# A change to a kernel

A Trainium2 kernel in Tile for eight cores. Each change is traced through the code before it is run; then its result is given, and at the end why.

## The inputs

From the reference program:

~~~python
kernel_name = 'mk_vit_tower_cls_d1_tok_img2048_r4_5ffa75'
~~~

The reference program's inputs, by name, type and shape, before any split over the cores:

~~~text
x: bfloat16 [8, 256, 64, 2]
cls_tok: bfloat16 [1, 1, 512]
L0_tok_log_dt: bfloat16 [256]
L0_tok_B_ri: bfloat16 [256, 64, 2]
L0_tok_inv_A_real: bfloat16 [256, 64]
L0_tok_A_imag: bfloat16 [256, 64]
L0_attn_c_attn_w: bfloat16 [576, 512]
L0_attn_c_attn_b: bfloat16 [576]
L0_attn_c_proj_w: bfloat16 [512, 512]
L0_attn_c_proj_b: bfloat16 [512]
L0_ffn_router_w: bfloat16 [32, 512]
L0_ffn_expert_bias: bfloat16 [32]
L0_ffn_gate_w: bfloat16 [32, 256, 512]
L0_ffn_up_w: bfloat16 [32, 256, 512]
L0_ffn_down_w: bfloat16 [32, 512, 256]
L0_ffn_shared_gate_w: bfloat16 [256, 512]
L0_ffn_shared_up_w: bfloat16 [256, 512]
L0_ffn_shared_down_w: bfloat16 [512, 256]
~~~

## The kernel

This version passes the check below. Parts that the changes do not touch are left out, as marked.

~~~python
import concourse.bass as bass
import concourse.tile as tile
from concourse import mybir
from concourse.libnrt import PhysicalAddress, get_dma_mask_from_physical, logical_to_physical_core_id
from concourse.masks import make_identity
F32 = mybir.dt.float32
BF = mybir.dt.bfloat16
F16 = mybir.dt.float16
I32 = mybir.dt.int32
U32 = mybir.dt.uint32
AF = mybir.ActivationFunctionType
OP = mybir.AluOpType
AX = mybir.AxisListType
GROUPS = [list(range(8))]
ALL = ("core_a", "core_b", "hbm")
MASKV = -30000.0
def input_shard_spec():
    return {
        "x": (None, ALL, None, None),
        "L0_tok_log_dt": (ALL,),
        "L0_tok_B_ri": (ALL, None, None),
        "L0_tok_inv_A_real": (ALL, None),
        "L0_tok_A_imag": (ALL, None),
        "L0_ffn_gate_w": (ALL, None, None),
        "L0_ffn_up_w": (ALL, None, None),
        "L0_ffn_down_w": (ALL, None, None),
    }
def bc(ap, axis, n):
    a = ap.unsqueeze(axis)
    shape = list(a.shape)
    shape[axis] = n
    return a.to_broadcast(shape)
class K:
    pass
class InOrder:
    def __init__(self, tc, eng, last=None):
        self.tc, self.eng, self.last = tc, eng, last
    def __getattr__(self, name):
        def call(*a, **kw):
            i = getattr(self.eng, name)(*a, **kw)
            if self.last is not None:
                self.tc.add_manual_dep(i.ins, self.last.ins.name, mybir.DependencyInfo(
                    mybir.DependencyClass.NoSync, mybir.DependencyReason.DATA), reason="issue order")
            self.last = i
            return i
        return call
def setup(k):
    nc, cp = k.nc, k.cp
    k.ident = cp.tile([128, 128], BF, name="ident")
    make_identity(nc, k.ident[:])
    k.ones = cp.tile([128, 128], BF, name="ones")
    nc.vector.memset(k.ones[:], 1.0)
    k.oned = cp.tile([128, 128], BF, name="oned")
    nc.vector.memset(k.oned[:], 1.0 / 512)
    k.zero = cp.tile([128, 512], BF, name="zero")
    nc.gpsimd.memset(k.zero[:], 0.0)
def masks(k):
    nc, cp = k.nc, k.cp
    G = k.gq
    k.mask_t = cp.tile([128, 128], BF, name="mask_t")
    G.memset(k.mask_t[:], 0.0)
    G.affine_select(out=k.mask_t[:], in_=k.mask_t[:], pattern=[[1, 128]], compare_op=OP.is_ge,
                            fill=MASKV, base=0, channel_multiplier=-1)
    k.mask_q = cp.tile([128, 128], BF, name="mask_q")
    G.memset(k.mask_q[:], 0.0)
    G.affine_select(out=k.mask_q[:], in_=k.mask_q[:], pattern=[[-1, 128]], compare_op=OP.is_ge,
                            fill=MASKV, base=0, channel_multiplier=1)
    k.mq2 = cp.tile([128, 256], BF, name="mq2")
    G.memset(k.mq2[:], 0.0)
    G.affine_select(out=k.mq2[:], in_=k.mq2[:], pattern=[[-1, 256]], compare_op=OP.is_ge,
                            fill=MASKV, base=128, channel_multiplier=1)
    k.mt2 = cp.tile([128, 256], BF, name="mt2")
    G.memset(k.mt2[:], 0.0)
    G.affine_select(out=k.mt2[:], in_=k.mt2[:], pattern=[[1, 256]], compare_op=OP.is_ge,
                            fill=MASKV, base=0, channel_multiplier=-1)
    k.sel = cp.tile([128, 4, 128], BF, name="sel")
    G.memset(k.sel[:], 0.0)
    for j in range(4):
        G.affine_select(out=k.sel[:], in_=k.sel[:], pattern=[[-1, 4], [0, 128]], compare_op=OP.not_equal,
                                fill=1.0, base=-32 * j, channel_multiplier=1)
    k.jm = cp.tile([128, 4], BF, name="jm")
    G.memset(k.jm[:], 1.0)
    G.affine_select(out=k.jm[:], in_=k.jm[:], pattern=[[-32, 4]], compare_op=OP.is_ge,
                            fill=0.0, base=0, channel_multiplier=1)
    G.affine_select(out=k.jm[:], in_=k.jm[:], pattern=[[32, 4]], compare_op=OP.is_ge,
                            fill=0.0, base=31, channel_multiplier=-1)
def transposes(k, pieces, evac, tag="pst", after=None):
    nc = k.nc
    ps = k.pst.tile([128, 1024], BF, name=tag)
    for i, (src, rows, cols) in enumerate(pieces):
        t = nc.tensor.transpose(ps[0:cols, i * 128:i * 128 + rows], src, k.ident[0:rows, 0:rows])
        if after is not None:
            k.tc.add_manual_dep(t.ins, after.ins.name, mybir.DependencyInfo(
                mybir.DependencyClass.NoSync, mybir.DependencyReason.DATA), reason="issue order")
    evac(ps)
def load_weights(k):
    nc, cp, ins = k.nc, k.cp, k.ins
    w = ins["L0_attn_c_attn_w"]
    k.wq_n = k.stg.tile([128, 4, 512], BF, name="wq_n")
    nc.sync.dma_start(out=k.wq_n[:], in_=w[0:512, :].rearrange("(a p) d -> p a d", p=128))
    k.wkv_n = k.stg.tile([64, 512], BF, name="wkv_n")
    nc.sync.dma_start(out=k.wkv_n[:], in_=w[512:576, :])
    k.wp_n = k.stg.tile([128, 4, 512], BF, name="wp_n")
    nc.sync.dma_start(out=k.wp_n[:], in_=ins["L0_attn_c_proj_w"].rearrange("(a p) d -> p a d", p=128))
    k.rw_n = k.stg.tile([32, 512], BF, name="rw_n")
    nc.sync.dma_start(out=k.rw_n[:], in_=ins["L0_ffn_router_w"][:, :])
    b = ins["L0_attn_c_attn_b"]
    k.bias_n = k.stg.tile([20, 128], BF, name="bias_n")
# ... lines 109 to 113 left out
    k.ebias = cp.tile([128, 32], BF, name="ebias")
    nc.sync.dma_start(out=k.ebias[:], in_=ins["L0_ffn_expert_bias"][:].partition_broadcast(128))
    k.g_n, k.u_n, k.d_n = [], [], []
    for e in range(5):
        g = k.stg.tile([128, 2, 512], BF, name=f"g_n{e}")
        u = k.stg.tile([128, 2, 512], BF, name=f"u_n{e}")
        d = k.stg.tile([128, 4, 256], BF, name=f"d_n{e}")
# ... lines 121 to 129 left out
def prep_attn_weights(k):
    nc, cp = k.nc, k.cp
    ident = k.ident
    k.bT = cp.tile([128, 20], F32, name="bT")
    def ev(ps):
        nc.scalar.copy(out=k.bT[:, 0:14], in_=ps[:, 0:14])
    transposes(k, [(k.bias_n[0:14, :], 14, 128)], ev)
    k.wqT = cp.tile([128, 4, 512], BF, name="wqT")
    k.wpT = cp.tile([128, 4, 512], BF, name="wpT")
    for dst, src in ((k.wqT, k.wq_n), (k.wpT, k.wp_n)):
        for kp in range(2):
            def ev(ps, dst=dst, kp=kp):
                nc.scalar.copy(out=dst[:, 2 * kp:2 * kp + 2, :].rearrange("p a m -> p (a m)"), in_=ps[:])
            transposes(k, [(src[:, a, (2 * kp + kk) * 128:(2 * kp + kk + 1) * 128], 128, 128)
                           for kk in range(2) for a in range(4)], ev, ("pst", "pse")[kp])
    k.wk4 = cp.tile([128, 4, 4, 32], BF, name="wk4")
    k.wv4 = cp.tile([128, 4, 4, 32], BF, name="wv4")
    def ev(ps):
        v = ps[:, 0:512].rearrange("p (a m) -> p a m", a=4)
        nc.scalar.copy(out=k.wk4[:], in_=bc(v[:, :, 0:32], 2, 4))
        nc.scalar.copy(out=k.wv4[:], in_=bc(v[:, :, 32:64], 2, 4))
    transposes(k, [(k.wkv_n[:, a * 128:(a + 1) * 128], 64, 128) for a in range(4)], ev)
    k.rwT = cp.tile([128, 4, 33], BF, name="rwT")
    def ev(ps):
        nc.scalar.copy(out=k.rwT[:, :, 0:32], in_=ps[:, 0:512].rearrange("p (a m) -> p a m", a=4)[:, :, 0:32])
    transposes(k, [(k.rw_n[:, a * 128:(a + 1) * 128], 32, 128) for a in range(4)], ev)
    nc.gpsimd.memset(k.rwT[:, :, 32:33], 1.0 / 512)
    k.rws = cp.tile([128, 32], F32, name="rws")
    ps = k.psm.tile([128, 512], F32, name="mm")
    for kt in range(4):
        nc.tensor.matmul(ps[:, 0:32], lhsT=k.ones[:], rhs=k.rwT[:, kt, 0:32], start=(kt == 0), stop=(kt == 3))
    nc.scalar.copy(out=k.rws[:], in_=ps[:, 0:32])
def prep_expert(k, e, after=None):
    nc, cp = k.nc, k.cp
    if e == 0:
        k.gTa = cp.tile([128, 4, 4, 256], BF, name="gTa")
        k.uTa = cp.tile([128, 4, 4, 256], BF, name="uTa")
        k.dTa = cp.tile([128, 4, 2, 512], BF, name="dTa")
    if e < 4:
        gT, uT, dT = k.gTa[:, e], k.uTa[:, e], k.dTa[:, e]
    else:
        gT = cp.tile([128, 4, 256], BF, name="gTs")[:]
        uT = cp.tile([128, 4, 256], BF, name="uTs")[:]
        dT = cp.tile([128, 2, 512], BF, name="dTs")[:]
    for tag, dst, src in (("pst", gT, k.g_n[e]), ("pse", uT, k.u_n[e])):
        def ev(ps, dst=dst):
            nc.scalar.copy(out=dst.rearrange("p a m -> p (a m)"), in_=ps[:])
        transposes(k, [(src[:, a, kt * 128:(kt + 1) * 128], 128, 128)
                       for kt in range(4) for a in range(2)], ev, tag, after)
    def ev(ps):
        nc.scalar.copy(out=dT.rearrange("p a m -> p (a m)"), in_=ps[:])
    transposes(k, [(k.d_n[e][:, a, it * 128:(it + 1) * 128], 128, 128)
                   for it in range(2) for a in range(4)], ev, ("pst", "pse")[e % 2], after)
    return gT, uT, dT
def s4_loads(k):
    nc, ins, sp = k.nc, k.ins, k.s4p
    x = ins["x"]
    xn = sp.tile([128, 2, 128], BF, name="xn")
    pn = sp.tile([128, 128], BF, name="pn")
    nc.vector.memset(pn[:], 0.0)
    dtt = sp.tile([128, 16], BF, name="dtt")
    for hh in range(2):
# ... lines 192 to 199 left out
        for hh in range(2):
# ... lines 201 to 204 left out
def s4(k):
    nc, ins = k.nc, k.ins
    sp = k.s4p
    tc = k.tc
    V, G, A = nc.vector, nc.gpsimd, nc.scalar
    xn, pn, dtt = k.xn, k.pn, k.dtt
    pp = k.pst.tile([128, 1024], BF, name="pst")
    for hh in range(2):
# ... lines 213 to 217 left out
    par = sp.tile([128, 3, 64], F32, name="par")
    V.tensor_copy(out=par[:], in_=pp[:, 0:384].rearrange("p (a m) -> p a m", a=3)[:, :, 0:64])
    px = k.pst.tile([128, 1024], BF, name="pse")
# ... lines 221 to 225 left out
    C = sp.tile([128, 2, 128], F32, name="C")
    V.tensor_copy(out=C[:].rearrange("p r (cc m) -> p (r cc) m", cc=2),
                  in_=px[:, 0:512].rearrange("p (a m) -> p a m", a=4)[:, :, 0:64])
    invA, Aim, Br, Bi = par[:, 0, 0:16], par[:, 0, 16:32], par[:, 1, 32:48], par[:, 2, 32:48]
    t = sp.tile([128, 24, 16], F32, name="t")
    T = lambda i: t[:, i, :]
    dt, ea, u, v, D, rD, one_u, u2, v2, zr, zi = [T(i) for i in range(11)]
    A.activation(out=dt, in_=dtt[:], func=AF.Exp)
    A.activation(out=ea, in_=invA, func=AF.Exp)
    V.scalar_tensor_tensor(out=u, in0=dt, scalar=0.5, in1=ea, op0=OP.mult, op1=OP.mult)
    V.scalar_tensor_tensor(out=v, in0=dt, scalar=0.5, in1=Aim, op0=OP.mult, op1=OP.mult)
    V.tensor_scalar(out=one_u, in0=u, scalar1=1.0, scalar2=None, op0=OP.add)
    V.tensor_mul(out=v2, in0=v, in1=v)
    V.tensor_mul(out=u2, in0=one_u, in1=one_u)
    V.tensor_add(out=D, in0=u2, in1=v2)
    V.reciprocal(out=rD, in_=D)
    a0, a1, a2, a3, a4, a5, a6, a7 = [T(i) for i in range(11, 19)]
    V.tensor_scalar(out=a0, in0=u, scalar1=-1.0, scalar2=1.0, op0=OP.mult, op1=OP.add)
    V.tensor_mul(out=a0, in0=a0, in1=one_u)
    V.tensor_sub(out=a0, in0=a0, in1=v2)
    Q = sp.tile([128, 2, 65, 16], F32, name="Q")
    V.memset(Q[:, 0, 0, :], 1.0)
    V.memset(Q[:, 1, 0, :], 0.0)
    V.tensor_mul(out=Q[:, 0, 1, :], in0=a0, in1=rD)
    V.scalar_tensor_tensor(out=Q[:, 1, 1, :], in0=v, scalar=2.0, in1=rD, op0=OP.mult, op1=OP.mult)
    sc = a1
    V.scalar_tensor_tensor(out=sc, in0=dt, scalar=2.0, in1=rD, op0=OP.mult, op1=OP.mult)
    G.tensor_mul(out=a2, in0=Br, in1=one_u)
    G.tensor_mul(out=a3, in0=Bi, in1=v)
    G.tensor_sub(out=a2, in0=a2, in1=a3)
    G.tensor_mul(out=a4, in0=Br, in1=v)
    G.tensor_mul(out=a5, in0=Bi, in1=one_u)
    G.tensor_add(out=a4, in0=a4, in1=a5)
    G.tensor_mul(out=a2, in0=a2, in1=sc)
    G.tensor_mul(out=a4, in0=a4, in1=sc)
    Ct = sp.tile([128, 2, 8, 16], F32, name="Ct")
    tmp = sp.tile([128, 4, 8, 16], F32, name="ctmp")
# ... lines 263 to 265 left out
    G.tensor_mul(out=tmp[:, 0], in0=Cr, in1=Gr)
    G.tensor_mul(out=tmp[:, 1], in0=Ci, in1=Gi)
    G.tensor_sub(out=Ct[:, 0], in0=tmp[:, 0], in1=tmp[:, 1])
    G.tensor_mul(out=tmp[:, 2], in0=Cr, in1=Gi)
    G.tensor_mul(out=tmp[:, 3], in0=Ci, in1=Gr)
    G.tensor_add(out=Ct[:, 1], in0=tmp[:, 2], in1=tmp[:, 3])
    q1 = sp.tile([128, 4, 32, 16], F32, name="q1")
    def cmul(or_, oi_, ar, ai, br, bi, t4, im=None):
        im = im or V
        im.tensor_mul(out=t4[2], in0=ar, in1=bi)
        im.tensor_mul(out=t4[3], in0=ai, in1=br)
        V.tensor_mul(out=t4[0], in0=ar, in1=br)
        V.tensor_mul(out=t4[1], in0=ai, in1=bi)
        V.tensor_sub(out=or_, in0=t4[0], in1=t4[1])
        V.tensor_add(out=oi_, in0=t4[2], in1=t4[3])
    def level(lv, im=None):
        m = 1 << lv
        cmul(Q[:, 0, m + 1:2 * m + 1], Q[:, 1, m + 1:2 * m + 1], Q[:, 0, 1:m + 1], Q[:, 1, 1:m + 1],
             bc(Q[:, 0, m, :], 1, m), bc(Q[:, 1, m, :], 1, m), [q1[:, i, 0:m] for i in range(4)], im)
    for lv in range(5):
        level(lv)
    V = InOrder(tc, V)
    G = InOrder(tc, G)
    P = sp.tile([128, 2, 8, 16], F32, name="P")
    pq = sp.tile([128, 4, 4, 16], F32, name="pq")
# ... lines 291 to 294 left out
    for m, n in ((1, 1), (2, 2), (4, 3)):
        cmul(P[:, 0, m + 1:m + n + 1], P[:, 1, m + 1:m + n + 1], P[:, 0, 1:n + 1], P[:, 1, 1:n + 1],
             bc(P[:, 0, m, :], 1, n), bc(P[:, 1, m, :], 1, n), [pq[:, i, 0:n] for i in range(4)])
    W = sp.tile([128, 2, 8, 8, 16], F32, name="W")
    wt = sp.tile([128, 4, 8, 8, 16], F32, name="wt")
    cr, ci = bc(Ct[:, 0], 1, 8), bc(Ct[:, 1], 1, 8)
    pr, pi = bc(P[:, 0, 0:8], 2, 8), bc(P[:, 1, 0:8], 2, 8)
    Qa = (Q[:, 0, 1:33], Q[:, 1, 1:33], bc(Q[:, 0, 32, :], 1, 32), bc(Q[:, 1, 32, :], 1, 32))
    G.tensor_mul(out=q1[:, 2], in0=Qa[0], in1=Qa[3])
    G.tensor_mul(out=q1[:, 3], in0=Qa[1], in1=Qa[2])
    G.tensor_mul(out=wt[:, 1], in0=ci, in1=pi)
    V.tensor_mul(out=wt[:, 0], in0=cr, in1=pr)
    V.tensor_mul(out=q1[:, 0], in0=Qa[0], in1=Qa[2])
    V.tensor_mul(out=q1[:, 1], in0=Qa[1], in1=Qa[3])
    V.tensor_sub(out=Q[:, 0, 33:65], in0=q1[:, 0], in1=q1[:, 1])
    V.tensor_sub(out=W[:, 0], in0=wt[:, 0], in1=wt[:, 1])
    G.tensor_mul(out=wt[:, 3], in0=ci, in1=pr)
    V.tensor_add(out=Q[:, 1, 33:65], in0=q1[:, 2], in1=q1[:, 3])
    V.tensor_mul(out=wt[:, 2], in0=cr, in1=pi)
    V.scalar_tensor_tensor(out=W[:, 1], in0=wt[:, 2], scalar=-1.0, in1=wt[:, 3], op0=OP.mult, op1=OP.subtract)
    k.gq = G
    prep_attn_weights(k)
    k.ew = [prep_expert(k, 0)]
    pk = [k.psa.tile([128, 8, 8, 8], F32, name=f"acc{i}") for i in range(2)]
    for r in range(2):
# ... lines 320 to 324 left out
    send = [sp.tile([128, 8, 4, 16], F32, name=f"send{a2}") for a2 in range(2)]
    recv = [sp.tile([128, 8, 4, 16], F32, name=f"recv{hh}") for hh in range(2)]
# ... lines 327 to 330 left out
    with tc.collective(replica_groups=GROUPS, shared_outs=[x[:] for x in recv], sems=1) as cc:
        (rs,) = cc.sems
        inc = 0
        for a2 in range(2):
            for hh in range(2):
                inc += cc.remote_dma_broadcast_einops(
                    recv[hh][64 * a2:64 * a2 + 64].rearrange("p r k h -> p r (k h)"),
                    send[a2][64 * hh:64 * hh + 64].rearrange("p r k h -> p (r k h)"), remote_sem=rs,
                    rearrange="R p (S f) -> S p R f")
        cc.wait_inc(rs, inc, acquire=[x[:] for x in recv])
    k.ew.append(prep_expert(k, 1, last))
    k.gq = InOrder(tc, nc.gpsimd, cc.last_trigger)
    hT = k.ap.tile([128, 4, 257], F32, name="hT")
    hb = k.ap.tile([128, 4, 257], BF, name="hb")
    sq = k.ap.tile([128, 4, 257], BF, name="sq")
    V = nc.vector
    cls = k.bT[:, 10:14].unsqueeze(2)
    V.tensor_copy(out=hT[:, :, 0:1], in_=cls)
    V.tensor_copy(out=hb[:, :, 0:1], in_=cls)
    A.activation(out=sq[:, :, 0:1], in_=cls, func=AF.Square)
    def place(t, hh):
        return t[:, :, 1:257].rearrange("p k (r x h) -> p k r x h", r=8, x=2)[:, :, :, hh, :]
    for hh in range(2):
        rv = recv[hh][:].rearrange("p r k h -> p k r h")
        V.tensor_copy(out=place(hb, hh), in_=rv)
        A.activation(out=place(sq, hh), in_=rv, func=AF.Square)
    for hh in range(2):
        k.hb_done = V.tensor_copy(out=place(hT, hh), in_=recv[hh][:].rearrange("p r k h -> p k r h"))
    masks(k)
    moe_setup(k)
    return hT, hb, sq
def layernorm(k, hT, out, pool, hb, sq, warm=0):
    nc = k.nc
    V, A, G, T = InOrder(k.tc, nc.vector), nc.scalar, nc.gpsimd, nc.tensor
    s1 = k.psa.tile([128, 512], F32, name="acc0")
    s2 = k.psa.tile([128, 512], F32, name="acc1")
    for kt in range(4):
        T.matmul(s1[:, 0:257], lhsT=k.oned[:], rhs=hb[:, kt, :], start=(kt == 0), stop=(kt == 3))
    for kt in range(4):
        last = T.matmul(s2[:, 0:257], lhsT=k.oned[:], rhs=sq[:, kt, :], start=(kt == 0), stop=(kt == 3))
    if warm:
        W = InOrder(k.tc, T, last)
        wm = k.psm.tile([128, 512], F32, name="mm")
        for _ in range(warm):
            W.matmul(wm[:], lhsT=k.ident[:], rhs=k.zero[:], start=True, stop=True)
    m = pool.tile([128, 257], F32, name="ln_m")
    V.tensor_copy(out=m[:], in_=s1[:, 0:257])
    d = pool.tile([128, 4, 257], F32, name="ln_d")
    G.tensor_sub(out=d[:, 2:4], in0=hT[:, 2:4], in1=bc(m[:], 1, 2))
    m2 = pool.tile([128, 257], F32, name="ln_m2")
    V.tensor_mul(out=m2[:], in0=m[:], in1=m[:])
    var = pool.tile([128, 257], F32, name="ln_var")
    V.tensor_sub(out=var[:], in0=s2[:, 0:257], in1=m2[:])
    V.tensor_scalar(out=var[:], in0=var[:], scalar1=0.0, scalar2=1e-5, op0=OP.max, op1=OP.add)
    A.activation(out=var[:], in_=var[:], func=AF.Ln)
    rstd = pool.tile([128, 257], F32, name="ln_rstd")
    A.activation(out=rstd[:], in_=var[:], func=AF.Exp, scale=-0.5)
    V.tensor_sub(out=d[:, 0:2], in0=hT[:, 0:2], in1=bc(m[:], 1, 2))
    for i in (0, 2):
        V.tensor_mul(out=out[:, i:i + 2], in0=d[:, i:i + 2], in1=bc(rstd[:], 1, 2))
    return W.last if warm else last
def attention(k, hT, hb, sq, rT, rb, rl, rq):
    nc = k.nc
    ap = k.ap
    V, G, A, T = nc.vector, nc.gpsimd, nc.scalar, nc.tensor
    SC = 32 ** -0.5
    hn = ap.tile([128, 4, 257], BF, name="hn")
    warm = layernorm(k, hT, hn, ap, hb, sq, warm=4)
    k.ew.append(prep_expert(k, 2, warm))
    qT = ap.tile([128, 4, 257], BF, name="qT")
    k4 = ap.tile([128, 257], BF, name="k4")
    v4 = ap.tile([128, 3, 128], BF, name="v4")
    ps = k.psm.tile([128, 512], F32, name="mm")
    for kt in range(4):
        T.matmul(ps[:, 0:257], lhsT=k.wk4[:, kt].rearrange("p a f -> p (a f)"), rhs=hn[:, kt, :], start=(kt == 0), stop=(kt == 3))
    A.activation(out=k4[:], in_=ps[:, 0:257], func=AF.Identity, bias=k.bT[:, 4:5])
    for m in range(4):
        ps = k.psm.tile([128, 512], F32, name="mm")
        for kt in range(4):
# ... lines 410 to 414 left out
    for i, (p0, n) in enumerate(((0, 128), (128, 128), (256, 1))):
        ps = k.psm.tile([128, 512], F32, name="mm")
        for kt in range(4):
            k.last_proj = T.matmul(ps[0:n, 0:128], lhsT=hn[:, kt, p0:p0 + n], rhs=k.wv4[:, kt].rearrange("p a f -> p (a f)"),
                     start=(kt == 0), stop=(kt == 3))
        V.tensor_copy(out=v4[0:n, i, :], in_=ps[0:n, 0:128])
    qC = ap.tile([128, 4, 4], BF, name="qC")
    V.tensor_mul(out=qC[:], in0=bc(qT[:, :, 256], 2, 4), in1=bc(k.jm[:], 1, 4))
    mx = ap.tile([128, 2, 4, 32], BF, name="mx")
    G.memset(mx[:], 0.0)
    RT = [slice(32 * j, 32 * j + 32) for j in range(4)]
    def bank(shape, mask):
        ps = k.psm.tile(shape, F32, name="mm")
        T.matmul(ps[:], lhsT=k.ident[:], rhs=bc(mask, 1, shape[1]), start=True, stop=False)
        return ps
    for jj in ((0, 1), (2, 3)):
        ps = {j: bank([128, 4, 128], k.mask_q[:]) for j in jj}
        for kt in range(4):
            for j in jj:
                k.last_max = T.matmul(ps[j][:, kt, :], lhsT=qT[RT[j], kt, 0:128], rhs=k4[RT[j], 0:128], start=False,
                                      stop=(kt == 3))
        for j in jj:
            V.reduce_max(out=mx[:, 0, j, 0:4], in_=ps[j][:], axis=AX.X)
    k.ew.append(prep_expert(k, 3, k.last_max))
    for kp in range(2):
        for jj in ((0, 1), (2, 3)):
            ps = {j: bank([128, 2, 256], k.mq2[:]) for j in jj}
            for kk in range(2):
                for j in jj:
                    T.matmul(ps[j][:, kk, :], lhsT=qT[RT[j], 2 * kp + kk, 128:256], rhs=k4[RT[j], 0:256],
                             start=False, stop=(kk == 1))
            for j in jj:
                V.reduce_max(out=mx[:, 1, j, 2 * kp:2 * kp + 2], in_=ps[j][:], axis=AX.X)
    nmT = ap.tile([128, 2, 128], BF, name="nmT")
    pt = k.pst.tile([128, 1024], BF, name="pst")
    for qt in range(2):
        T.transpose(pt[:, qt * 128:(qt + 1) * 128], mx[:, qt].rearrange("p a b -> p (a b)"), k.ident[:])
    V.tensor_scalar(out=nmT[:], in0=pt[:, 0:256].rearrange("p (a b) -> p a b", a=2), scalar1=-1.0, scalar2=None, op0=OP.mult)
    psC = k.psm.tile([128, 512], F32, name="mm")
    T.matmul(psC[0:16, 0:257], lhsT=qC[:].rearrange("p a b -> p (a b)"), rhs=k4[:], start=True, stop=True)
    mxC = ap.tile([16, 4], F32, name="mxC")
    V.reduce_max(out=mxC[:, 0:1], in_=psC[0:16, 0:257], axis=AX.X)
    V.tensor_scalar(out=mxC[:, 1:2], in0=mxC[:, 0:1], scalar1=-SC, scalar2=None, op0=OP.mult)
    eC = ap.tile([16, 257], F32, name="eC")
    A.activation(out=eC[:], in_=psC[0:16, 0:257], func=AF.Exp, bias=mxC[:, 1:2], scale=SC, accum_out=mxC[:, 2:3])
    V.reciprocal(out=mxC[:, 3:4], in_=mxC[:, 2:3])
    pC = ap.tile([16, 257], BF, name="pC")
    V.tensor_scalar(out=pC[:], in0=eC[:], scalar1=mxC[:, 3:4], scalar2=None, op0=OP.mult)
    pCT = ap.tile([128, 3, 16], BF, name="pCT")
    pt = k.pst.tile([128, 1024], BF, name="pst")
    for i, (p0, n) in enumerate(((0, 128), (128, 128), (256, 1))):
        T.transpose(pt[0:n, i * 16:(i + 1) * 16], pC[:, p0:p0 + n], k.ident[0:16, 0:16])
    V.tensor_copy(out=pCT[:, 0:2], in_=pt[:, 0:32].rearrange("p (a b) -> p a b", a=2))
    V.tensor_copy(out=pCT[0:1, 2], in_=pt[0:1, 32:48])
    E0 = [ap.tile([128, 4, 256], BF, name=f"E0_{j}") for j in range(4)]
    E1 = [ap.tile([128, 4, 128], BF, name=f"E1_{j}") for j in range(4)]
    nmf = nmT[:].rearrange("p a b -> p (a b)")
    ctxT = ap.tile([128, 4, 257], BF, name="ctxT")
    def scores0(kp):
        for jj in ((0, 1), (2, 3)):
            ps = {j: bank([128, 2, 256], k.mt2[:]) for j in jj}
            for kk in range(2):
                kt = 2 * kp + kk
                for j in jj:
                    T.matmul(ps[j][:, kk, :], lhsT=k4[RT[j], 0:128], rhs=qT[RT[j], kt, 0:256], start=False, stop=False)
                for j in jj:
                    k.last_score = T.matmul(ps[j][:, kk, :], lhsT=k.sel[RT[j], kt, :], rhs=nmf[RT[j]], start=False,
                                            stop=(kk == 1))
            for j in jj:
                A.activation(out=E0[j][:, 2 * kp:2 * kp + 2, :], in_=ps[j][:], func=AF.Exp, scale=SC)
    def scores1():
        for jj in ((0, 1), (2, 3)):
            ps = {j: bank([128, 4, 128], k.mask_t[:]) for j in jj}
            for kt in range(4):
                for j in jj:
                    T.matmul(ps[j][:, kt, :], lhsT=k4[RT[j], 128:256], rhs=qT[RT[j], kt, 128:256], start=False, stop=False)
                for j in jj:
                    T.matmul(ps[j][:, kt, :], lhsT=k.sel[RT[j], kt, :], rhs=nmT[RT[j], 1, :], start=False, stop=(kt == 3))
            for j in jj:
                A.activation(out=E1[j][:], in_=ps[j][:], func=AF.Exp, scale=SC)
    def context(kp):
        pc = k.psa.tile([128, 2, 256], F32, name="acc0")
        pd = k.psa.tile([128, 2, 256], F32, name="acc1")
# ... lines 498 to 502 left out
        ld = ap.tile([128, 2, 256], F32, name=f"ld{kp}")
        A.activation(out=ld[:], in_=pd[:], func=AF.Ln)
        A.activation(out=ld[:], in_=ld[:], func=AF.Exp, scale=-1.0)
        V.tensor_mul(out=ld[:], in0=pc[:], in1=ld[:])
        V.tensor_scalar(out=ctxT[:, 2 * kp:2 * kp + 2, 0:256], in0=ld[:], scalar1=k.bT[:, 5:6], scalar2=None, op0=OP.add)
# ... lines 508 to 513 left out
    psC = k.psm.tile([128, 512], F32, name="mm")
    for i, n in enumerate((128, 128, 1)):
        T.matmul(psC[:, 0:16], lhsT=v4[0:n, i, :], rhs=pCT[0:n, i, :], start=(i == 0), stop=(i == 2))
    cC = ap.tile([128, 4, 4], F32, name="cC")
    V.tensor_mul(out=cC[:], in0=psC[:, 0:16].rearrange("p (a b) -> p a b", a=4), in1=bc(k.jm[:], 1, 4))
    cC1 = ap.tile([128, 4], F32, name="cC1")
    V.reduce_sum(out=cC1[:], in_=cC[:], axis=AX.X)
    V.tensor_scalar(out=ctxT[:, :, 256], in0=cC1[:], scalar1=k.bT[:, 5:6], scalar2=None, op0=OP.add)
    for m in range(4):
        ps = k.psm.tile([128, 512], F32, name="mm")
        for kt in range(4):
            T.matmul(ps[:, 0:257], lhsT=k.wpT[:, kt, m * 128:(m + 1) * 128], rhs=ctxT[:, kt, :], start=(kt == 0), stop=(kt == 3))
        V.scalar_tensor_tensor(out=rT[:, m, :], in0=ps[:, 0:257], scalar=k.bT[:, 6 + m:7 + m], in1=hT[:, m, :],
                               op0=OP.add, op1=OP.add)
        A.copy(out=rb[:, m, :], in_=rT[:, m, :])
        G.tensor_sub(out=rl[:, m, :], in0=rT[:, m, :], in1=rb[:, m, :])
        A.activation(out=rq[:, m, :], in_=rT[:, m, :], func=AF.Square)
def router(k, pool, rb, rl, rq):
    nc = k.nc
    ap = k.ap
    V, A, T = nc.vector, nc.scalar, nc.tensor
    ps = k.psm.tile([128, 512], F32, name="mm")
    pv = ps[:, 0:102].rearrange("p (a b) -> p a b", a=3)
    for i, (p0, n) in enumerate(((1, 128), (129, 128), (0, 1))):
        for src in (rb, rl):
            for kt in range(4):
                T.matmul(pv[0:n, i, 0:33], lhsT=src[:, kt, p0:p0 + n], rhs=k.rwT[:, kt, :],
                         start=(src is rb and kt == 0), stop=(src is rl and kt == 3))
        for kt in range(4):
            T.matmul(pv[0:n, i, 33:34], lhsT=rq[:, kt, p0:p0 + n], rhs=k.oned[:, 0:1], start=(kt == 0), stop=(kt == 3))
    lr = ap.tile([128, 3, 34], F32, name="lr")
    V.memset(lr[:, 2, :], 0.0)
    V.tensor_copy(out=lr[:, 0:2], in_=pv[:, 0:2])
    V.tensor_copy(out=lr[0:1, 2], in_=pv[0:1, 2])
    st = ap.tile([128, 3], F32, name="st")
    V.tensor_mul(out=st[:], in0=lr[:, :, 32], in1=lr[:, :, 32])
    V.tensor_sub(out=st[:], in0=lr[:, :, 33], in1=st[:])
    V.tensor_scalar(out=st[:], in0=st[:], scalar1=0.0, scalar2=1e-5, op0=OP.max, op1=OP.add)
    A.activation(out=st[:], in_=st[:], func=AF.Ln)
    A.activation(out=st[:], in_=st[:], func=AF.Exp, scale=-0.5)
    lg = ap.tile([128, 3, 32], F32, name="lg")
    V.tensor_mul(out=lg[:], in0=bc(k.rws[:], 1, 3), in1=bc(lr[:, :, 32], 2, 32))
    V.tensor_sub(out=lg[:], in0=lr[:, :, 0:32], in1=lg[:])
    V.tensor_mul(out=lg[:], in0=lg[:], in1=bc(st[:], 2, 32))
    ab = ap.tile([128, 3, 32], F32, name="ab")
    A.activation(out=ab[:], in_=lg[:], func=AF.Abs)
    A.activation(out=ab[:], in_=ab[:], func=AF.Exp, scale=-1.0)
    A.activation(out=ab[:], in_=ab[:], func=AF.Ln, bias=1.0)
    V.scalar_tensor_tensor(out=ab[:], in0=lg[:], scalar=0.0, in1=ab[:], op0=OP.max, op1=OP.add)
    V.tensor_scalar(out=ab[:], in0=ab[:], scalar1=1e-36, scalar2=None, op0=OP.max)
    sc = ap.tile([128, 3, 32], F32, name="sc")
    A.activation(out=sc[:], in_=ab[:], func=AF.Ln)
    A.activation(out=sc[:], in_=sc[:], func=AF.Exp, scale=0.5)
    bi = ap.tile([128, 3, 32], F32, name="bi")
    V.tensor_add(out=bi[:], in0=sc[:], in1=bc(k.ebias[:], 1, 3))
    m8 = ap.tile([128, 3, 8], F32, name="m8")
    p = ap.tile([128, 3, 32], F32, name="p")
    sm = ap.tile([128, 3], F32, name="sm")
    V.memset(sm[:], 1.0)
    for i, n in enumerate((128, 128, 1)):
        V.max(out=m8[0:n, i, :], in_=bi[0:n, i, :])
        V.scalar_tensor_tensor(out=p[0:n, i, :], in0=bi[0:n, i, :], scalar=m8[0:n, i, 3:4], in1=sc[0:n, i, :],
                               op0=OP.is_ge, op1=OP.mult, accum_out=sm[0:n, i:i + 1])
    V.tensor_scalar(out=sm[:], in0=sm[:], scalar1=1e-20, scalar2=None, op0=OP.add)
    V.reciprocal(out=sm[:], in_=sm[:])
    ps_ = pool.tile([128, 8, 3, 4], F32, name="p_send")
    V.memset(ps_[:], 0.0)
    for i, n in enumerate((128, 128, 1)):
        V.tensor_scalar(out=ps_[0:n, :, i, :], in0=p[0:n, i, :].rearrange("p (s e) -> p s e", s=8),
                        scalar1=sm[0:n, i:i + 1], scalar2=None, op0=OP.mult)
    return ps_
def ffn_act(k, pool, gT, uT, rhs_of, n, tag):
    nc = k.nc
    V, A = nc.vector, nc.scalar
    act = pool.tile([128, 2, 512], BF, name=f"act{tag}")
    for it in range(2):
        pg = k.psm.tile([128, 512], F32, name="mm")
        pu = k.psm.tile([128, 512], F32, name="mm")
# ... lines 592 to 594 left out
        g = pool.tile([128, 512], BF, name=f"gc{tag}")
        u = pool.tile([128, 512], BF, name=f"uc{tag}")
# ... lines 597 to 601 left out
NJ = 17
NA = 18
CH = 3
NV = 20
TRASH = 2056
PROWS = 35 * 128
def moe_setup(k):
    nc, cp = k.nc, k.cp
    G = k.gq
    k.xall = nc.dram_tensor("xall", [2056, 512], BF)
    k.part = nc.dram_tensor("part", [PROWS, 512], BF)
    k.tri = cp.tile([128, 128], BF, name="tri")
    G.memset(k.tri[:], 1.0)
    G.affine_select(out=k.tri[:], in_=k.tri[:], pattern=[[1, 128]], compare_op=OP.is_gt, fill=0.0, base=0,
                    channel_multiplier=-1)
    k.rst = cp.tile([128, 4, NJ], F32, name="rst")
    G.memset(k.rst[:], 1.0)
    G.memset(k.rst[:, :, 0:1], 0.0)
    def iota(name, shape, dt, pattern, base=0, cm=0):
        t = cp.tile(shape, dt, name=name)
        G.iota(t[:], pattern=pattern, base=base, channel_multiplier=cm, allow_small_or_imprecise_dtypes=True)
        return t
    k.iob = iota("iob", [128, 128, NJ], F16, [[1, 128], [0, NJ]])
    k.ioa = iota("ioa", [128, NA, NJ], F16, [[1, NA], [0, NJ]])
    k.ids = iota("ids", [128, NJ], F16, [[128, NJ]], cm=1)
    k.trash = iota("trash", [128, NA], F32, [[128, NA]], base=TRASH, cm=1)
    k.ones32 = cp.tile([128, 4], F32, name="ones32")
    G.memset(k.ones32[:], 1.0)
    k.lim = iota("lim", [128, 4, 5], F32, [[0, 4], [128 * CH, 5]], base=128 * CH)
    k.iov = iota("iov", [128, NV, 3], F32, [[1, NV], [0, 3]])
    w = NV * CH + NA
    k.vidx = cp.tile([128, w], U32, name="vidx")
    G.memset(k.vidx[:], 0)
    k.vpw = cp.tile([128, w], F32, name="vpw")
    G.memset(k.vpw[:], 0.0)
    k.vsct = iota("vsct", [128, 5, NA], U32, [[0, 5], [128, NA]], base=TRASH, cm=1)
def build_index(k, mp, prl):
    nc = k.nc
    V, A, G, T = nc.vector, nc.scalar, nc.gpsimd, nc.tensor
    p4 = mp.tile([128, 4, NJ], F32, name="p4")
# ... lines 642 to 645 left out
    mk = mp.tile([128, 4, NJ], BF, name="mk")
    V.tensor_scalar(out=mk[:], in0=p4[:], scalar1=0.0, scalar2=None, op0=OP.is_gt)
    pi = k.psm.tile([128, 512], F32, name="mm")
    mkf = mk[:].rearrange("p e j -> p (e j)")
    T.matmul(pi[:, 0:68], lhsT=k.tri[:], rhs=mkf, start=True, stop=True)
    pt = k.psm.tile([128, 512], F32, name="mm")
    T.matmul(pt[:, 0:68], lhsT=k.ones[:], rhs=mkf, start=True, stop=True)
    inc = mp.tile([128, 4, NJ], F32, name="inc")
    V.tensor_tensor_scan(out=inc[:].rearrange("p e j -> p (e j)"), data0=k.rst[:].rearrange("p e j -> p (e j)"),
                         data1=pt[:, 0:68], initial=0.0, op0=OP.mult, op1=OP.add)
    pos = mp.tile([128, 4, NJ], F32, name="pos")
# ... lines 657 to 659 left out
    off = mp.tile([128, 4, NJ], F32, name="off")
    V.tensor_scalar(out=off[:], in0=mk[:], scalar1=-4096.0, scalar2=4096.0, op0=OP.mult, op1=OP.add)
    V.tensor_add(out=pos[:], in0=pos[:], in1=off[:])
    posi = mp.tile([128, 4, NJ], I32, name="posi")
    V.tensor_copy(out=posi[:], in_=pos[:])
    bi = mp.tile([128, 4, NJ], I32, name="posbi")
    V.tensor_scalar(out=bi[:], in0=posi[:], scalar1=127, scalar2=None, op0=OP.bitwise_and)
    ai = mp.tile([128, 4, NJ], I32, name="posai")
    V.tensor_scalar(out=ai[:], in0=posi[:], scalar1=7, scalar2=None, op0=OP.arith_shift_right)
    pb = mp.tile([128, 4, NJ], F16, name="posb")
    V.tensor_copy(out=pb[:], in_=bi[:])
    pa = mp.tile([128, 4, NJ], F16, name="posa")
    V.tensor_copy(out=pa[:], in_=ai[:])
    p16 = mp.tile([128, 4, NJ], F16, name="p16")
    V.tensor_copy(out=p16[:], in_=p4[:])
    ge = mp.tile([128, 4, 5], F32, name="ge")
    V.tensor_tensor(out=ge[:], in0=bc(inc[:, :, 16], 2, 5), in1=k.lim[:], op=OP.is_gt)
    ov = mp.tile([128, 4], F32, name="ov")
    V.reduce_sum(out=ov[:], in_=ge[:], axis=AX.X)
    cum = mp.tile([128, 4], F32, name="cum")
    V.tensor_tensor_scan(out=cum[:], data0=k.ones32[:], data1=ov[:], initial=0.0, op0=OP.mult, op1=OP.add)
    gv = mp.tile([128, NV, 3], F32, name="gv")
    V.tensor_tensor(out=gv[:], in0=k.iov[:], in1=bc(cum[:, 0:3], 1, NV), op=OP.is_ge)
    ev = mp.tile([128, NV], F32, name="ev")
    V.reduce_sum(out=ev[:], in_=gv[:], axis=AX.X)
    k.evi = mp.tile([128, NV], I32, name="evi")
    V.tensor_copy(out=k.evi[:], in_=ev[:])
    k.cumi = mp.tile([128, 4], I32, name="cumi")
# ... lines 688 to 690 left out
def expert_index(k, mp, e):
    nc = k.nc
    V, A, G, T = nc.vector, nc.scalar, nc.gpsimd, nc.tensor
    pa, pb, p16 = k.pa, k.pb, k.p16
    ob = mp.tile([128, 128, NJ], F16, name=f"ob{e}")
    V.tensor_tensor(out=ob[:], in0=bc(pb[:, e], 1, 128), in1=k.iob[:], op=OP.is_equal)
    ra = mp.tile([128, 2, NA, NJ], F16, name=f"ra{e}")
    eq = mp.tile([128, NA, NJ], F16, name=f"eq{e}")
# ... lines 699 to 701 left out
    ps = k.psm.tile([128, 512], F32, name="mm")
# ... lines 703 to 705 left out
    pw = mp.tile([128, NA], F32, name=f"pw{e}")
    A.copy(out=pw[:], in_=ps[:, NA:2 * NA])
    idx = mp.tile([128, NA], U32, name=f"idx{e}")
    A.copy(out=idx[:], in_=ps[:, 0:NA])
    sf = mp.tile([128, NA], F32, name=f"sf{e}")
    V.scalar_tensor_tensor(out=sf[:], in0=pw[:], scalar=0.0, in1=k.trash[:], op0=OP.is_le, op1=OP.mult)
    sct = mp.tile([128, NA], U32, name=f"sct{e}")
# ... lines 713 to 720 left out
def expert_chunk(k, pool, cols, gT, uT, dT):
    nc, tc = k.nc, k.tc
    V, A, T = nc.vector, nc.scalar, nc.tensor
    n = 128 * len(cols)
    xg = []
    for idx, _, _ in cols:
        g = pool.tile([128, 512], BF, name="xg")
# ... lines 728 to 730 left out
    xt = pool.tile([128, 4, 512], BF, name="xt")
    for i in range(len(cols)):
        ps = k.pst.tile([128, 1024], BF, name=("pst", "pse")[i % 2])
# ... lines 734 to 739 left out
    for i, (_, sct, pw) in enumerate(cols):
        po = k.psa.tile([128, 512], F32, name=f"acc{i % 2}")
        for it in range(2):
            T.matmul(po[:], lhsT=act[:, it, i * 128:(i + 1) * 128], rhs=dT(it), start=(it == 0), stop=(it == 1))
        y = pool.tile([128, 512], BF, name="y")
# ... lines 745 to 749 left out
        prev.append(s)
def first_chunk(k, pool, e):
    gT, uT, dT = k.ew[e]
    cols = [(k.idx[e][:, a:a + 1], k.sct[e][:, a:a + 1], k.pw[e][:, a:a + 1]) for a in range(CH)]
    expert_chunk(k, pool, cols, lambda kt, it: gT[:, kt, it * 128:(it + 1) * 128],
                 lambda kt, it: uT[:, kt, it * 128:(it + 1) * 128], lambda it: dT[:, it, :])
def further_chunk(k, pool, v):
    e = k.nc.values_load(k.evi[0:1, v:v + 1], engines=(mybir.EngineType.PE,), min_val=0, max_val=3)
    vs = k.vsct[:].rearrange("p a b -> p (a b)")
    cols = [(k.vidx[:, c:c + 1], vs[:, c:c + 1], k.vpw[:, c:c + 1]) for c in range(CH * v, CH * v + CH)]
    def one(t, kt, lo, hi):
        return t[:, bass.ds(e, 1), kt, lo:hi].rearrange("p o m -> p (o m)")
    expert_chunk(k, pool, cols, lambda kt, it: one(k.gTa, kt, it * 128, it * 128 + 128),
                 lambda kt, it: one(k.uTa, kt, it * 128, it * 128 + 128), lambda it: one(k.dTa, it, 0, 512))
def agather(k, out, in_, pattern, **kw):
    with k.tc.collective(replica_groups=GROUPS, shared_outs=[out], sems=1) as cc:
        (rs,) = cc.sems
        inc = cc.remote_dma_broadcast_einops(out, in_, remote_sem=rs, **pattern)
        cc.wait_inc(rs, inc, acquire=[out])
def moe(k, hn2, rb, out):
    nc, tc, ap = k.nc, k.tc, k.ap
    V, A, G, T = nc.vector, nc.scalar, nc.gpsimd, nc.tensor
    with tc.sbuf_pool(name="moe", bufs=1) as mp, tc.sbuf_pool(name="moe2", bufs=2) as mp2, \
            tc.sbuf_pool(name="moe6", bufs=6) as mp6:
        class PL:
            @staticmethod
            def tile(shape, dt, name):
                return (mp6 if name in ("xg", "y") else mp2).tile(shape, dt, name=name)
        prl = mp.tile([128, 8, 12], F32, name="prl")
        pr = k.pst.tile([128, 1024], BF, name="pst")
        for t in range(2):
            for kt in range(4):
                T.transpose(pr[:, (t * 4 + kt) * 128:(t * 4 + kt + 1) * 128], hn2[:, kt, 1 + t * 128:129 + t * 128], k.ident[:])
        rows = mp.tile([128, 2, 512], BF, name="rows")
        A.copy(out=rows[:].rearrange("p t d -> p (t d)"), in_=pr[:])
        xv = k.xall[0:2048, :].rearrange("(t r p) d -> r t p d", r=8, t=2)
        pc = k.pst.tile([128, 1024], BF, name="pse")
        for kt in range(4):
            T.transpose(pc[0:1, kt * 128:(kt + 1) * 128], hn2[:, kt, 0:1], k.ident[:])
        rowc = mp.tile([1, 512], BF, name="rowc")
        V.tensor_copy(out=rowc[:], in_=pc[0:1, 0:512])
        nc.sync.dma_start(out=k.xall[2048:2049, :], in_=rowc[:])
        with tc.collective(replica_groups=GROUPS, shared_outs=[prl[:], xv], sems=2) as cc:
# ... lines 793 to 796 left out
            cc.wait_inc(s0, i0, acquire=[prl[:]])
            cc.wait_inc(s1, i1, acquire=[xv])
        build_index(k, mp, prl)
        expert_index(k, mp, 0)
# ... lines 801 to 803 left out
        base = mp.tile([128, 2, 512], F32, name="base")
        basec = mp.tile([1, 512], F32, name="basec")
        for i, (p0, n) in enumerate(((1, 128), (129, 128), (0, 1))):
            po = k.psm.tile([128, 512], F32, name="mm")
# ... lines 808 to 821 left out
        def more(v, step):
            with tc.If(nov > v):
                for i in range(v, min(v + step, NV)):
                    further_chunk(k, PL, i)
                if v + step < NV:
                    more(v + step, 4)
        more(2, 2)
        red = [mp.tile([128, 8, 512], BF, name=f"red{t}") for t in range(2)]
        allc = mp.tile([8, 512], BF, name="allc")
        allf = [mp.tile([128, 8, 512], BF, name=f"allf{t}") for t in range(2)]
        fins = [mp.tile([128, 512], BF, name=f"fin{t}") for t in range(2)]
        for t in range(2):
            G.memset(allf[t][:], 0.0)
        wm = k.psa.tile([128, 512], F32, name="acc0")
        for _ in range(16):
            T.matmul(wm[:], lhsT=k.ident[:], rhs=k.zero[:], start=True, stop=True)
        with tc.collective(replica_groups=GROUPS, sems=5,
# ... lines 839 to 842 left out
            finc = mp.tile([1, 512], BF, name="finc")
            for t in range(2):
                if t == 1:
                    cc.wait_inc(cc.sems[2], incc, acquire=[allc[:]])
                    po = k.psm.tile([128, 512], F32, name="mm")
# ... lines 848 to 850 left out
                po = k.psm.tile([128, 512], F32, name="mm")
# ... lines 852 to 868 left out
def kernel(tc, ins, outs):
# ... lines 870 to 873 left out
    with tc.sbuf_pool(name="const", bufs=1) as cp, tc.sbuf_pool(name="attn", bufs=1) as ap, \
# ... lines 875 to 877 left out
        rT = ap.tile([128, 4, 257], F32, name="rT")
        rb, rl, rq = [ap.tile([128, 4, 257], BF, name=n) for n in ("rb", "rl", "rq")]
        hn2 = ap.tile([128, 4, 257], BF, name="hn2")
        with tc.sbuf_pool(name="att", bufs=1) as k.ap:
            with tc.sbuf_pool(name="stg", bufs=1) as k.stg:
# ... lines 883 to 887 left out
                attention(k, hT, hb, sq, rT, rb, rl, rq)
            z = nc.sync.dma_start(out=k.part[:, :].rearrange("(a p) d -> p a d", p=128), in_=bc(k.zero[:], 1, PROWS // 128))
            tc.add_manual_dep(z.ins, k.hb_done.ins.name,
                              mybir.DependencyInfo(mybir.DependencyClass.Sync, mybir.DependencyReason.DATA),
                              reason="after the exchange")
            k.ps = router(k, ap, rb, rl, rq)
            layernorm(k, rT, hn2, k.ap, rb, rq)
        k.ap = ap
        moe(k, hn2, rb, outs[0])
~~~

## The check

Each version is built for the chip and then run in the instruction-level simulator with its race detector on. The run must end, and the outputs must be finite and agree with the reference within bounds. A version can fail by a data race, a semaphore race, a deadlock, NaN or inf, wrong values, a read of memory that it has not written, or a refusal by the build. The simulator fills memory that was never written with NaN and refuses most reads of bytes that still belong to an earlier tile. Tile gives a tile its slot at its first write; tiles of one tag take their slots in the order in which the code first writes them, while other ready work may be reordered; a deadlock over slots is found when the kernel is built.

## Change 1, to the kernel above

~~~diff
--- before.py
+++ after.py
@@ -65,14 +65,9 @@
     G.memset(k.mask_q[:], 0.0)
     G.affine_select(out=k.mask_q[:], in_=k.mask_q[:], pattern=[[-1, 128]], compare_op=OP.is_ge,
                             fill=MASKV, base=0, channel_multiplier=1)
-    k.mq2 = cp.tile([128, 256], BF, name="mq2")
-    G.memset(k.mq2[:], 0.0)
-    G.affine_select(out=k.mq2[:], in_=k.mq2[:], pattern=[[-1, 256]], compare_op=OP.is_ge,
-                            fill=MASKV, base=128, channel_multiplier=1)
-    k.mt2 = cp.tile([128, 256], BF, name="mt2")
-    G.memset(k.mt2[:], 0.0)
-    G.affine_select(out=k.mt2[:], in_=k.mt2[:], pattern=[[1, 256]], compare_op=OP.is_ge,
-                            fill=MASKV, base=0, channel_multiplier=-1)
+def selectors(k):
+    nc, cp = k.nc, k.cp
+    G = k.gq
     k.sel = cp.tile([128, 4, 128], BF, name="sel")
     G.memset(k.sel[:], 0.0)
     for j in range(4):
@@ -159,7 +154,7 @@
     for kt in range(4):
         nc.tensor.matmul(ps[:, 0:32], lhsT=k.ones[:], rhs=k.rwT[:, kt, 0:32], start=(kt == 0), stop=(kt == 3))
     nc.scalar.copy(out=k.rws[:], in_=ps[:, 0:32])
-def prep_expert(k, e, after=None):
+def prep_expert(k, e, after=None, evac_after=None):
     nc, cp = k.nc, k.cp
     if e == 0:
         k.gTa = cp.tile([128, 4, 4, 256], BF, name="gTa")
@@ -177,7 +172,10 @@
         transposes(k, [(src[:, a, kt * 128:(kt + 1) * 128], 128, 128)
                        for kt in range(4) for a in range(2)], ev, tag, after)
     def ev(ps):
-        nc.scalar.copy(out=dT.rearrange("p a m -> p (a m)"), in_=ps[:])
+        c = nc.scalar.copy(out=dT.rearrange("p a m -> p (a m)"), in_=ps[:])
+        if evac_after is not None:
+            k.tc.add_manual_dep(c.ins, evac_after.ins.name, mybir.DependencyInfo(
+                mybir.DependencyClass.NoSync, mybir.DependencyReason.DATA), reason="issue order")
     transposes(k, [(k.d_n[e][:, a, it * 128:(it + 1) * 128], 128, 128)
                    for it in range(2) for a in range(4)], ev, ("pst", "pse")[e % 2], after)
     return gT, uT, dT
@@ -338,7 +336,6 @@
                     send[a2][64 * hh:64 * hh + 64].rearrange("p r k h -> p (r k h)"), remote_sem=rs,
                     rearrange="R p (S f) -> S p R f")
         cc.wait_inc(rs, inc, acquire=[x[:] for x in recv])
-    k.ew.append(prep_expert(k, 1, last))
     k.gq = InOrder(tc, nc.gpsimd, cc.last_trigger)
     hT = k.ap.tile([128, 4, 257], F32, name="hT")
     hb = k.ap.tile([128, 4, 257], BF, name="hb")
@@ -353,15 +350,15 @@
     for hh in range(2):
         rv = recv[hh][:].rearrange("p r k h -> p k r h")
         V.tensor_copy(out=place(hb, hh), in_=rv)
-        A.activation(out=place(sq, hh), in_=rv, func=AF.Square)
+        sq_last = A.activation(out=place(sq, hh), in_=rv, func=AF.Square)
     for hh in range(2):
         k.hb_done = V.tensor_copy(out=place(hT, hh), in_=recv[hh][:].rearrange("p r k h -> p k r h"))
+    k.ew.append(prep_expert(k, 1, last, sq_last))
     masks(k)
-    moe_setup(k)
     return hT, hb, sq
 def layernorm(k, hT, out, pool, hb, sq, warm=0):
     nc = k.nc
-    V, A, G, T = InOrder(k.tc, nc.vector), nc.scalar, nc.gpsimd, nc.tensor
+    V, A, G, T = InOrder(k.tc, nc.vector), nc.scalar, k.gq, nc.tensor
     s1 = k.psa.tile([128, 512], F32, name="acc0")
     s2 = k.psa.tile([128, 512], F32, name="acc1")
     for kt in range(4):
@@ -389,6 +386,32 @@
     for i in (0, 2):
         V.tensor_mul(out=out[:, i:i + 2], in0=d[:, i:i + 2], in1=bc(rstd[:], 1, 2))
     return W.last if warm else last
+def layernorm2(k, hT, out, pool, hb, sq):
+    nc = k.nc
+    V, A, G, T = nc.vector, nc.scalar, nc.gpsimd, nc.tensor
+    s1 = k.psa.tile([128, 512], F32, name="acc0")
+    s2 = k.psa.tile([128, 512], F32, name="acc1")
+    for kt in range(4):
+        T.matmul(s1[:, 0:257], lhsT=k.oned[:], rhs=hb[:, kt, :], start=(kt == 0), stop=(kt == 3))
+    for kt in range(4):
+        last = T.matmul(s2[:, 0:257], lhsT=k.oned[:], rhs=sq[:, kt, :], start=(kt == 0), stop=(kt == 3))
+    m = pool.tile([128, 257], F32, name="ln_m")
+    A.copy(out=m[:], in_=s1[:, 0:257])
+    m2 = pool.tile([128, 257], F32, name="ln_m2")
+    A.activation(out=m2[:], in_=s1[:, 0:257], func=AF.Square)
+    ms = pool.tile([128, 257], F32, name="ln_ms")
+    A.copy(out=ms[:], in_=s2[:, 0:257])
+    var = pool.tile([128, 257], F32, name="ln_var")
+    G.tensor_sub(out=var[:], in0=ms[:], in1=m2[:])
+    G.tensor_scalar(out=var[:], in0=var[:], scalar1=0.0, scalar2=1e-5, op0=OP.max, op1=OP.add)
+    A.activation(out=var[:], in_=var[:], func=AF.Ln)
+    rstd = pool.tile([128, 257], F32, name="ln_rstd")
+    A.activation(out=rstd[:], in_=var[:], func=AF.Exp, scale=-0.5)
+    d = pool.tile([128, 4, 257], F32, name="ln_d")
+    for e, i in ((V, 0), (G, 2)):
+        e.tensor_sub(out=d[:, i:i + 2], in0=hT[:, i:i + 2], in1=bc(m[:], 1, 2))
+    for e, i in ((V, 0), (G, 2)):
+        e.tensor_mul(out=out[:, i:i + 2], in0=d[:, i:i + 2], in1=bc(rstd[:], 1, 2))
 def attention(k, hT, hb, sq, rT, rb, rl, rq):
     nc = k.nc
     ap = k.ap
@@ -397,6 +420,8 @@
     hn = ap.tile([128, 4, 257], BF, name="hn")
     warm = layernorm(k, hT, hn, ap, hb, sq, warm=4)
     k.ew.append(prep_expert(k, 2, warm))
+    selectors(k)
+    moe_setup(k)
     qT = ap.tile([128, 4, 257], BF, name="qT")
     k4 = ap.tile([128, 257], BF, name="k4")
     v4 = ap.tile([128, 3, 128], BF, name="v4")
@@ -427,6 +452,8 @@
         ps = k.psm.tile(shape, F32, name="mm")
         T.matmul(ps[:], lhsT=k.ident[:], rhs=bc(mask, 1, shape[1]), start=True, stop=False)
         return ps
+    def mask_half(ps, lo, mask):
+        return T.matmul(ps[:, :, lo:lo + 128], lhsT=k.ident[:], rhs=bc(mask, 1, 2), start=False, stop=True)
     for jj in ((0, 1), (2, 3)):
         ps = {j: bank([128, 4, 128], k.mask_q[:]) for j in jj}
         for kt in range(4):
@@ -438,11 +465,13 @@
     k.ew.append(prep_expert(k, 3, k.last_max))
     for kp in range(2):
         for jj in ((0, 1), (2, 3)):
-            ps = {j: bank([128, 2, 256], k.mq2[:]) for j in jj}
+            ps = {j: k.psm.tile([128, 2, 256], F32, name="mm") for j in jj}
             for kk in range(2):
                 for j in jj:
                     T.matmul(ps[j][:, kk, :], lhsT=qT[RT[j], 2 * kp + kk, 128:256], rhs=k4[RT[j], 0:256],
-                             start=False, stop=(kk == 1))
+                             start=(kk == 0), stop=False)
+            for j in jj:
+                mask_half(ps[j], 128, k.mask_q[:])
             for j in jj:
                 V.reduce_max(out=mx[:, 1, j, 2 * kp:2 * kp + 2], in_=ps[j][:], axis=AX.X)
     nmT = ap.tile([128, 2, 128], BF, name="nmT")
@@ -472,14 +501,15 @@
     ctxT = ap.tile([128, 4, 257], BF, name="ctxT")
     def scores0(kp):
         for jj in ((0, 1), (2, 3)):
-            ps = {j: bank([128, 2, 256], k.mt2[:]) for j in jj}
+            ps = {j: k.psm.tile([128, 2, 256], F32, name="mm") for j in jj}
             for kk in range(2):
                 kt = 2 * kp + kk
                 for j in jj:
-                    T.matmul(ps[j][:, kk, :], lhsT=k4[RT[j], 0:128], rhs=qT[RT[j], kt, 0:256], start=False, stop=False)
+                    T.matmul(ps[j][:, kk, :], lhsT=k4[RT[j], 0:128], rhs=qT[RT[j], kt, 0:256], start=(kk == 0), stop=False)
                 for j in jj:
-                    k.last_score = T.matmul(ps[j][:, kk, :], lhsT=k.sel[RT[j], kt, :], rhs=nmf[RT[j]], start=False,
-                                            stop=(kk == 1))
+                    T.matmul(ps[j][:, kk, :], lhsT=k.sel[RT[j], kt, :], rhs=nmf[RT[j]], start=False, stop=False)
+            for j in jj:
+                k.last_score = mask_half(ps[j], 0, k.mask_t[:])
             for j in jj:
                 A.activation(out=E0[j][:, 2 * kp:2 * kp + 2, :], in_=ps[j][:], func=AF.Exp, scale=SC)
     def scores1():
@@ -526,8 +556,11 @@
         V.scalar_tensor_tensor(out=rT[:, m, :], in0=ps[:, 0:257], scalar=k.bT[:, 6 + m:7 + m], in1=hT[:, m, :],
                                op0=OP.add, op1=OP.add)
         A.copy(out=rb[:, m, :], in_=rT[:, m, :])
-        G.tensor_sub(out=rl[:, m, :], in0=rT[:, m, :], in1=rb[:, m, :])
-        A.activation(out=rq[:, m, :], in_=rT[:, m, :], func=AF.Square)
+        (V if m == 3 else G).tensor_sub(out=rl[:, m, :], in0=rT[:, m, :], in1=rb[:, m, :])
+        if m < 2:
+            A.activation(out=rq[:, m, :], in_=rT[:, m, :], func=AF.Square)
+        else:
+            V.tensor_mul(out=rq[:, m, :], in0=rT[:, m, :], in1=rT[:, m, :])
 def router(k, pool, rb, rl, rq):
     nc = k.nc
     ap = k.ap
@@ -780,7 +813,7 @@
         for t in range(2):
             for kt in range(4):
                 T.transpose(pr[:, (t * 4 + kt) * 128:(t * 4 + kt + 1) * 128], hn2[:, kt, 1 + t * 128:129 + t * 128], k.ident[:])
-        rows = mp.tile([128, 2, 512], BF, name="rows")
+        rows = k.ap.tile([128, 2, 512], BF, name="rows")
         A.copy(out=rows[:].rearrange("p t d -> p (t d)"), in_=pr[:])
         xv = k.xall[0:2048, :].rearrange("(t r p) d -> r t p d", r=8, t=2)
         pc = k.pst.tile([128, 1024], BF, name="pse")
@@ -891,6 +924,6 @@
                               mybir.DependencyInfo(mybir.DependencyClass.Sync, mybir.DependencyReason.DATA),
                               reason="after the exchange")
             k.ps = router(k, ap, rb, rl, rq)
-            layernorm(k, rT, hn2, k.ap, rb, rq)
+            layernorm2(k, rT, hn2, k.ap, rb, rq)
         k.ap = ap
         moe(k, hn2, rb, outs[0])
~~~

### Trace

1. Hunks in order.
- `masks` loses `mq2` and `mt2` (512 B each in `cp`). `sel` and `jm` move into a new `selectors(k)`.
- `prep_expert` gains `evac_after`, an edge on its last copy only. The call for expert 1 moves below the squares and now passes `sq_last`. `moe_setup` leaves `s4`.
- `layernorm` takes `G` from `k.gq`.
- New `layernorm2` uses tags `acc0`, `acc1`, `ln_m`, `ln_m2`, `ln_ms` (new), `ln_var`, `ln_rstd`, `ln_d`.
- `attention` calls `selectors` and `moe_setup` after `prep_expert(k, 2, warm)`.
- The `mm` banks of the second max pass and of `scores0` lose `bank(...)` and gain `mask_half` at the end.
- `rl` for m=3, and `rq` for m=2 and 3, move to Vector.
- `rows` moves from `mp` to `k.ap`.
- The second norm becomes `layernorm2`.

2. Are the masks equal? The old `mq2` kept 128 + p - i >= 0. Columns 0..127 always keep. In columns 128..255, with i' = i - 128, the test is p - i' >= 0, which is `mask_q`. The old `mt2` kept i - p >= 0. Columns 0..127 are `mask_t`, and columns 128..255 always keep because p <= 127. The calls use `lo=128` with `mask_q` and `lo=0` with `mask_t`. The output `ps[:, :, lo:lo + 128]` is [128, 2, 128], and `bc(mask, 1, 2)` has the same shape. The values match.

3. Written bits, max pass, kp=0, j=0. The kk=0 matmul has `start=True`, clears the bank's bits and writes columns 0..255. The kk=1 matmul has `start=False` on columns 256..511, whose bits are clear, so it overwrites. `mask_half` then adds at columns 128..255 and 384..511, where the bits are set. The Trainium skill's PSUM page names this idiom: the first-matmul flag once per bank, later groups on disjoint columns. For kp=1 the indices are kt=2 and 3 on a fresh tile, and the result is the same.

4. Could kk=1 be queued ahead of kk=0? They write disjoint columns, and a late clear would make the mask overwrite kk=1's scores. Two TensorE instructions on one bank of one tensor get queue order, and PSUM writes land in issue order. `router` also depends on this: its `rq` group has `start=True` in the bank of the 0:33 group, with operands from other engines. kk=0 also has its operands no later in program order. Nothing printed gives kk=1 a reason to overtake.

5. `scores0`, jj=(0,1): score kk=0 starts, sel kk=0 adds, score kk=1 overwrites clear columns, sel kk=1 adds, and the mask adds last. Every column gets score plus -max, and the masked ones get -30000 as well. `Exp` follows the mask because it reads the whole tile. `k.last_score` is still a matmul instruction, so an edge on it remains valid.

6. Row tiles: neighbours j=0 and j=1 write different banks, as each `ps[j]` is its own tile. The mask uses all 128 rows and comes after row-tile matmuls into its bank. The skill's collision case is two different row tiles of one tiling mode. Here one tile spans the whole array, and matmuls complete in program order.

7. Does every mask name still have a writer before its reader? `mask_t` and `mask_q` stay in `masks`, called in `s4`. `jm` is first read by `qC` and `sel` by `scores0`; both come after `selectors(k)`. No printed line still reads `mq2` or `mt2`. `k.part` is written by the zero DMA after `attention` returns, so `moe_setup` has created it. `k.iob`, `k.tri` and the rest are read inside `moe`.

8. Is there a cycle on GpSimd? The chain is last_trigger, masks, the `ln_d` subtraction, selectors, `moe_setup`. The subtraction waits for `m`, from `s1`, from `hb`, from `recv`. None of those needs `sel` or a `moe_setup` tile. Closed.

9. Expert 1: tags go `pst`, `pse`, `pse`. The last copy waits for `sq_last`, which reads `recv` and needs nothing from expert 1's transposes. The g and u copies carry no edge, so `pse` frees for the d transposes. The next user of these tags is expert 2, as before. `sq_last` is bound in the loop above its use.

10. `layernorm2` operands: Scalar reads `s1` and `s2` from PSUM. GpSimd touches `ms`, `m2`, `var`, `m`, `d`, `rstd`, `hT` and `out`, all SBUF. var = E[x²] - m², clamped, plus 1e-5, as before. Halves 0:2 and 2:4 cover `hn2`. Each reused `ln_*` tag had its readers in the first norm, all feeding `hn` before this one. `ln_ms` is written before it is read.

11. `rl` and `rq`: all four m are still written, in bf16, from `rT` and `rb`, with operands at partition 0. The square equals the activation's.

12. `rows`: `moe` runs after `k.ap = ap`, so the tile lies in the outer pool, which outlives the sends.

13. Space: outer pool +2048 B, `att` +1028 B, `cp` -1024 B. Printed tiles: `cp` 51,750, outer 14,768, `att` 46,548, `stg` 41,216, `s4p` 58,528. If all are reserved together the sum is 212,810 B against about 208 KiB, and rounding tiles to 32 B would add about 820 and pass it. The pools' nesting is in left-out lines of `kernel`, and `s4p` tiles are dead before most of `att` is first written. Whether the sum applies at once stays open.

14. Weighing: no logical fault was found. The riskiest new access is the kk=1 `start=False` matmul on columns no start wrote; `start=(kk == 0)` on the same bank closes it. The remaining threat is a refusal for space, which the printed lines do not settle. The forecast is a pass, with that reserve.

Verdict before the run: it passes the check (chance of passing: 66 in 100).

### Result

The version was refused by the build.

~~~text
ValueError: Not enough space for pool "s4" with 57.15625 kb per partition, max_allocated=0 in MemoryType.SB. There was 56.375 kb per partition left
Pool allocated at kernel.py:1047
~~~

## Trying a fix

Step 13 found this threat: its 58,528 B for `s4p` are the message's 57.15625 kb, against 56.375 kb, 57,728 B, left. `s4` is short by 800 B. Storing E[x²] in `ln_var` and subtracting there removes the added `ln_ms`, 1,056 B rounded, while `rows` and `layernorm2` both keep their intended purpose.

~~~diff
--- before.py
+++ after.py
@@ -400,8 +400,7 @@
     m2 = pool.tile([128, 257], F32, name="ln_m2")
     A.activation(out=m2[:], in_=s1[:, 0:257], func=AF.Square)
-    ms = pool.tile([128, 257], F32, name="ln_ms")
-    A.copy(out=ms[:], in_=s2[:, 0:257])
     var = pool.tile([128, 257], F32, name="ln_var")
-    G.tensor_sub(out=var[:], in0=ms[:], in1=m2[:])
+    A.copy(out=var[:], in_=s2[:, 0:257])
+    G.tensor_sub(out=var[:], in0=var[:], in1=m2[:])
     G.tensor_scalar(out=var[:], in0=var[:], scalar1=0.0, scalar2=1e-5, op0=OP.max, op1=OP.add)
     A.activation(out=var[:], in_=var[:], func=AF.Ln)
~~~

Without `ln_ms`, 57,728 + 1,056 = 58,784 B should remain for the 58,528 B of `s4`, a margin of 256 B. The in-place subtraction reads and writes equal fp32 elements, and Tile orders it after the Scalar copy. `rows` only moves bytes between pools that coexist in `moe`. The main risk is a fault that the refusal hid, such as the accumulation with `start=(kk == 0)`; it weighs less than the closed arithmetic. Chance of passing: 84 in 100.

The patched version passed the check.

The pass confirms that pool `s4` now fits and that no fault behind the refusal shows in the check; the patched version was not run on a chip. It does not measure the forecast's margin of 256 B. The patch cures the fault and keeps every hunk's aim. It gives up a separate slot: the Scalar copy now waits for the first norm's `ln_var`. Returning `rows` to `mp` would free 2,048 B but undo that hunk.

## Why change 1 failed

The message sets the full size of pool `s4` against what is left per partition. The rule that decides is that a pool is placed whole, at its full size, in what the open pools leave, whatever tiles are live. Change 1 did not alter `s4`; it enlarged the pools around it by a net 2,080 B, rounded: `rows` 2,048 and `ln_ms` 1,056, less 1,024 for `mq2` and `mt2`. By this count the version before it had about 1,280 B spare, so it could be built.

On a chip. The build refuses this version, so no program exists and nothing reaches a chip.

The trace in hindsight. Step 13 reached the cause and then let it go. Its five totals recount exactly, and its rounding of about 820 B recounts as 822. That gives 213,632 B against about 212,800 B, about 800 B over. The actual shortfall agrees with this.

The line that misled is "`s4p` tiles are dead before most of `att` is first written". As a remark on lifetimes it may stand, but it is no reason to doubt the sum. Slot timing decides which tile holds a slot; it does not shrink a pool.

Step 13 is also wrong to leave the nesting to the left-out lines, since it was largely printed. `att` encloses `stg` in `kernel`. `s4` creates `hT`, `hb` and `sq` from `k.ap`, reads `recv` from `k.s4p`, and calls `prep_expert`, whose sources are `stg` tiles. So all three pools are open together there, beside `cp` and the outer pool.

Step 14 then ranked an overflow already counted below a pass. Its claim that the printed lines do not settle the space is false, because the printed tiles, rounded, already exceed the limit. Its finding of no logical fault agrees with the run: the patched version passed with the `start=(kk == 0)` accumulation unchanged.

To carry over. When a change moves a tile to a longer-lived pool or adds one, sum every pool open together at its full rounded size; whether tiles are live at the same moment does not reduce that sum. Functions that use several pools at once show which are open together.
